# A change to a kernel

A Trainium2 kernel in Tile. Each change is traced through the code before it is run; then its result is given, and at the end why.

## The inputs

From the reference program:

~~~python
kernel_name = 'mk_gnn_preln_d1_gnn_r8_d8cb73'
_drawn_inputs = setup_inputs
def setup_inputs(seed: int=0):
    np.random.seed(seed)
    _w = jnp.asarray
    def _rec_inputs():
        import jax
        import jax.numpy as jnp
        _gk = jax.random.key(seed)
        x = -0.0001006 + 1 * jax.random.normal(jax.random.fold_in(_gk, 1), (12500, 48), jnp.float32)
        src = jax.random.randint(jax.random.fold_in(_gk, 2), (400000,), 0, 12500, jnp.int32)
        dst = jnp.minimum((12500 * jax.random.uniform(jax.random.fold_in(_gk, 3), (400000,)) ** 2.0).astype(jnp.int32), 99999)
        _o = jnp.argsort(dst, stable=True)
        src = src[_o]
        dst = dst[_o]
        edge_attr_32 = 0.000189758 + 1.00013 * jax.random.normal(jax.random.fold_in(_gk, 11), (400000, 32), jnp.float32)
        return (x, src, dst, edge_attr_32)
    x, src, dst, edge_attr_32 = _rec_inputs()
    def _L0_gnn_setup():
        import jax, jax.numpy as jnp
        import numpy as np
        N_NODES = 12500
        key = jax.random.key(seed)
        k1, k2, k3, k4, k5, k6 = jax.random.split(key, 6)
        node_dim, edge_dim, hidden = (48, 32, 128)
        E = 200000
        x = jax.random.normal(k1, (N_NODES, node_dim), dtype=jnp.float32)
        edge_index = jax.random.randint(k2, (2, E), 0, N_NODES, dtype=jnp.int64)
        edge_attr = jax.random.normal(k3, (E, edge_dim), dtype=jnp.float32)
        in_dim = 2 * node_dim + edge_dim
        s1 = 1.0 / np.sqrt(in_dim)
        s2 = 1.0 / np.sqrt(hidden)
        W1 = jax.random.uniform(k4, (in_dim, hidden), minval=-s1, maxval=s1, dtype=jnp.float32)
        b1 = jax.random.uniform(k5, (hidden,), minval=-s1, maxval=s1, dtype=jnp.float32)
        W2 = jax.random.uniform(k6, (hidden, node_dim), minval=-s2, maxval=s2, dtype=jnp.float32)
        b2 = jnp.zeros((node_dim,), dtype=jnp.float32)
        return {'x': x, 'edge_index': edge_index, 'edge_attr': edge_attr, 'W1': W1, 'b1': b1, 'W2': W2, 'b2': b2}
    _L0_gnn_all = _L0_gnn_setup()
    _L0_gnn_in = {k: v for k, v in _L0_gnn_all.items() if k in ('W1', 'b1', 'W2', 'b2')}
    del _L0_gnn_all
    return {'x': x, 'src': src, 'dst': dst, 'edge_attr_32': edge_attr_32, 'L0_gnn_W1': _L0_gnn_in['W1'], 'L0_gnn_b1': _L0_gnn_in['b1'], 'L0_gnn_W2': _L0_gnn_in['W2'], 'L0_gnn_b2': _L0_gnn_in['b2']}
def setup_inputs(seed=0):
    import zlib
    import numpy as np
    out = dict(_drawn_inputs(seed))
    spreads = {'L0_gnn_b2': (0.0, 0.1)}
    factors = {}
    for name, (base, spread) in spreads.items():
        noise = np.random.default_rng([zlib.crc32(name.encode()), seed]).standard_normal(out[name].shape)
        drawn = base * np.exp(spread * noise) if base else spread * noise
        out[name] = jnp.asarray(drawn.astype(out[name].dtype))
    for name, factor in factors.items():
        out[name] = (out[name] * factor).astype(out[name].dtype)
    return out
~~~

## The kernel

This version passes the check below. Parts that the changes do not touch are left out, as marked.

~~~python
from contextlib import ExitStack
import concourse.bass as bass
import concourse.tile as tile
from concourse import mybir
from concourse.masks import make_identity
from concourse._compat import with_exitstack
F32 = mybir.dt.float32
I32 = mybir.dt.int32
AF = mybir.ActivationFunctionType
ALU = mybir.AluOpType
AX = mybir.AxisListType
PSUM = bass.MemoryType.PSUM
DRAM = bass.MemoryType.DRAM
P = 128
N, D, DE, HID, E = 12500, 48, 32, 128, 400000
NR = 98
NPAD = P * NR
ROWS = 99 * P
NT = E // P
T = 8
CE = T * P
NCH = (NT + T - 1) // T
W = 80
GQ = 12
OFF = -(NCH - 3) % GQ
L = 1024
FAR = L - W
END_L = 4 * W
MID = FAR / 2
BLK = 512
STORE = 2
NOUT = NPAD + L
PIECES = 8
PIECE = NOUT // PIECES
FIRST = 8 * T
HALF = (W - 1) / 2
K = W + DE
I16 = mybir.dt.int16
U8 = mybir.dt.uint8
COLS = 1
ROWS0 = 1
END = NT // T
PARTS = (
    (True, 0, 24, 1), (True, 24, 18, 28), (True, 42, 12, 48),
    (False, 54, 28, 60), (False, 82, 32, 88),
)
PART = sum(n for _, _, n, _ in PARTS)
BASE = 120
RPART = 14
BT0 = 16512
SEG0 = 123424
SEG_SIZE = 8 * L
SEG, NEXT, SEG2 = 135, 136, 137
PLACE0 = 138
WIDTH = 140
SLOTS = (NCH + 2 + P - 1) // P
MOST = 32
def tiles_of(first, part):
    n = (END - first) * part // P
    return [first + (P * (j + 1) + part - 1) // part - 1 for j in range(n)]
BYCOLS = tiles_of(COLS, PART)
BYROWS = tiles_of(ROWS0, RPART)
EPS = 1e-5
G = 5
GTPI = 125
GNIT = NT // GTPI
GNACC = 4
def node_tables(nc, tc, keep, bt, x, ident, w1, b1, tab_a, tab_b, loads, most, check, rest):
    slices = [(0, 8), (8, 16), (24, 20), (44, 20), (64, 20), (84, 14)]
    ns = len(slices)
    x_v = x.rearrange("(p r) d -> p r d", p=P)
    tb_v = tab_b[:NPAD, :].rearrange("(p r) h -> p r h", p=P)
    ta_v = tab_a[:NPAD, :].rearrange("(p r) h -> p r h", p=P)
    with ExitStack() as es:
        node = es.enter_context(tc.tile_pool(name="node", bufs=3))
        ps_t = es.enter_context(tc.tile_pool(name="ps_t", bufs=3, space=PSUM))
        ps_n = es.enter_context(tc.tile_pool(name="ps_n", bufs=3, space=PSUM))
        ps_s = es.enter_context(tc.tile_pool(name="ps_s", bufs=1, space=PSUM))
        es.enter_context(tc.manual_schedule())
        eps = keep.tile([P, 1], F32, name="eps")
        nc.vector.memset(eps, EPS)
        wb = keep.tile([2 * D, 2, HID], F32, name="wb")
        wa = keep.tile([2 * D + 1, 2, HID], F32, name="wa")
        nc.vector.memset(wb, 0.0)
        nc.vector.memset(wa, 0.0)
        xs = []
        for j, (r0, rb) in enumerate(slices):
            t = keep.tile([P, rb, D], F32, name=f"xs{j}")
            nc.sync.dma_start(t, x_v[:, r0 : r0 + rb, :])
            xs.append(t)
        for k in range(2):
            nc.scalar.dma_start(wb[k * D : (k + 1) * D, k, :], w1[D : 2 * D, :])
        for k in range(2):
            nc.scalar.dma_start(wa[k * D : (k + 1) * D, k, :], w1[:D, :])
            nc.scalar.dma_start(wa[2 * D :, k, :], b1.rearrange("(o h) -> o h", o=1))
        first = keep.tile([P, 1], F32, name="first")
        nc.scalar.activation(first, eps, AF.Sqrt)
        hts = []
        for j, (r0, rb) in enumerate(slices):
            ht = keep.tile([2 * D + 1, rb // 2, P], F32, name=f"ht{j}")
            nc.gpsimd.memset(ht[2 * D :, :, :], 1.0)
            hts.append(ht)
        loads()
        each = ps_s.tile([P, 2, NR], F32, name="each")
        total, rstd = each[:, 0, :], each[:, 1, :]
        sqs = {}
        def centre(j):
            r0, rb = slices[j]
            h = xs[j]
            of = total[:, r0 : r0 + rb]
            nc.vector.tensor_reduce(of, h, AX.X, ALU.add)
            nc.vector.scalar_tensor_tensor(
                h, of.unsqueeze(2).to_broadcast([P, rb, D]), -1.0 / D, h,
                op0=ALU.mult, op1=ALU.add,
            )
            sqs[j] = node.tile([P, rb, D], F32, name="sq")
            nc.scalar.activation(sqs[j], h, AF.Square)
        def scale(j):
            r0, rb = slices[j]
            h = xs[j]
            of = rstd[:, r0 : r0 + rb]
            var = node.tile([P, rb], F32, name="var")
            nc.vector.tensor_reduce(var, sqs.pop(j), AX.X, ALU.add)
            std = node.tile([P, rb], F32, name="std")
            nc.scalar.activation(std, var, AF.Sqrt, bias=eps, scale=1.0 / D)
            nc.vector.reciprocal(of, std)
            nc.vector.tensor_mul(h, h, of.unsqueeze(2).to_broadcast([P, rb, D]))
        def turn(j):
            rb = slices[j][1]
            h = xs[j]
            for g in range(0, rb // 2, 4):
                n = min(4, rb // 2 - g)
                p_t = ps_t.tile([2 * D, 4, P], F32, name="p_t")
                for q in range(n):
                    nc.tensor.transpose(
                        p_t[:, q, :],
                        h[:, 2 * (g + q) : 2 * (g + q) + 2, :].rearrange("p r d -> p (r d)"),
                        ident,
                    )
                nc.scalar.activation(hts[j][: 2 * D, g : g + n, :], p_t[:, :n, :], AF.Relu)
        def table(j, wt, tv, dve):
            r0, rb = slices[j]
            rows = wt.shape[0]
            t = node.tile([P, rb, HID], F32, name="tab")
            for g in range(0, rb // 2, 2):
                n = min(2, rb // 2 - g)
                p_n = ps_n.tile([P, 2, 2 * HID], F32, name="p_n")
                for q in range(n):
                    nc.tensor.matmul(
                        p_n[:, q, :], hts[j][:rows, g + q, :],
                        wt.rearrange("k a h -> k (a h)"), start=True, stop=True,
                    )
                to = t[:, 2 * g : 2 * (g + n), :].rearrange("p r h -> p (r h)")
                of = p_n[:, :n, :].rearrange("p q h -> p (q h)")
                if dve and g % 4:
                    nc.vector.tensor_copy(to, of)
                else:
                    nc.scalar.copy(to, of)
            nc.sync.dma_start(tv[:, r0 : r0 + rb, :], t)
        def turned(j):
            r0, rb = slices[j]
            bt_v = bt.rearrange("h (p r) -> h p r", r=NR)
            for g in range(0, rb // 2, 4):
                n = min(4, rb // 2 - g)
                for k in range(2):
                    p_n = ps_n.tile([P, 2, 2 * HID], F32, name="p_n")
                    of = p_n.rearrange("h a b -> h (a b)")[:, : n * P]
                    nc.tensor.matmul(
                        of, wb[:, k, :],
                        hts[j][: 2 * D, g : g + n, :].rearrange("k q p -> k (q p)"),
                        start=True, stop=True,
                    )
                    r = r0 + 2 * g + k
                    to = bt_v[:, :, r : r + 2 * n - 1 : 2].rearrange("h p q -> h q p")
                    of = of.rearrange("h (q p) -> h q p", p=P)
                    if k:
                        nc.vector.tensor_copy(to, of)
                    else:
                        nc.scalar.copy(to, of)
        for i in range(ns + 3):
            if i < ns:
                centre(i)
            if 0 <= i - 1 < ns:
                scale(i - 1)
            if 0 <= i - 2 < ns:
                turn(i - 2)
            if i == ns + 1:
                most()
            if i == ns + 2:
                check()
            if 0 <= i - 3 < ns:
                table(i - 3, wb, tb_v, i >= ns)
        for j in range(ns):
            turned(j)
        for j in range(ns):
            table(j, wa, ta_v, True)
        rest()
def windows(nc, tc, gp, bt, ident, idx, x_t, tab_a, tab_b, dst, edge_t, w1, w2s, b2s, out_t):
    srci, rel, bw, wrow, last, degs = idx
    with ExitStack() as es:
        seg = es.enter_context(tc.tile_pool(name="segs", bufs=1))
        segs = [seg.tile([P, 2, L], F32, name=f"seg{k}") for k in range(2)]
        one = es.enter_context(tc.tile_pool(name="wone", bufs=1))
        ld = es.enter_context(tc.tile_pool(name="ld", bufs=3))
        gtp = es.enter_context(tc.tile_pool(name="gtp", bufs=3))
        wp = es.enter_context(tc.tile_pool(name="wp", bufs=3))
        ps_p = es.enter_context(tc.tile_pool(name="ps_p", bufs=2, space=PSUM))
        ps_g = es.enter_context(tc.tile_pool(name="ps_g", bufs=2, space=PSUM))
        ps_f = es.enter_context(tc.tile_pool(name="ps_f", bufs=1, space=PSUM))
        xp = es.enter_context(tc.tile_pool(name="xp", bufs=2))
        ps_w = es.enter_context(tc.tile_pool(name="ps_w", bufs=1, space=PSUM))
        wnum = ps_w.tile([P, W], F32, name="wnum")
        nc.vector.tensor_scalar_add(wnum, wrow, -HALF)
        bt8 = bt.bitcast(U8)
        for _, _, n, at in PARTS:
            nc.vector.tensor_scalar(
                last[:, :, at : at + n], last[:, :, at : at + n], 4, BT0,
                op0=ALU.mult, op1=ALU.add,
            )
        rows_at = slice(BASE, BASE + 1 + RPART)
# ... lines 221 to 238 left out
        for k in range(3):
            rhs = one.tile([P, HID], F32, name=f"rhs{k}")
# ... lines 241 to 245 left out
        def group(c):
            return divmod(c + OFF, GQ)
        def begin(g):
            return max(0, g * GQ - OFF)
        def numbers(c, at, n, engine):
            got = []
            for k in range(0, n, MOST):
                got += nc.values_load_multi_w_load_instructions(
                    last[c % P : c % P + 1, c // P, at + k : at + min(k + MOST, n)],
                    engines=[engine], min_val=0, max_val=1 << 23,
                    skip_runtime_bounds_check_because="numbers of nodes, and what is made of them",
                )[1]
            return got
        def node(n):
            return n.with_bounds(min_val=0, max_val=N - 1)
        def rows(c, nodes):
            for k, n in enumerate(nodes):
                e = (c - ROWS0) * RPART + k
                of = BYROWS[e // P]
                if of not in gss:
                    gss[of] = gtp.tile([P, HID], F32, name="gs")
                n = n.with_bounds(min_val=0, max_val=4 * HID * (N - 1))
                nc.sync.dma_start(
                    gss[of].bitcast(U8)[e % P : e % P + 1, :],
                    tab8[bass.ds(n, 4 * HID)].rearrange("(o h) -> o h", o=1),
                )
        regs = {}
        def load(c, part):
            dve, first, n, at = PARTS[part]
            n = max(0, min(n, len(BYCOLS) * P - ((c - COLS) * PART + first))) if c >= COLS else 0
            engine = mybir.EngineType.DVE if dve else mybir.EngineType.Activation
            if part == 0 and 2 <= c < NCH + 2:
                base, *nodes = numbers(c, at - 1, n + 1, engine)
                st[c - 2]["base"] = base
            else:
                nodes = numbers(c, at, n, engine) if n else []
            regs[c, part] = nodes
        def columns(c, part):
            dve, first, _, _ = PARTS[part]
            copy = nc.vector.tensor_copy if dve else nc.scalar.copy
            for k, at in enumerate(regs.pop((c, part), [])):
                j, e = divmod((c - COLS) * PART + first + k, P)
                of = BYCOLS[j]
                if of not in gts:
                    gts[of] = gtp.tile([HID, P], F32, name="gt")
                at = at.with_bounds(
                    min_val=BT0, max_val=BT0 + 4 * (N - 1), guaranteed_mod_val=0, out_of_modulus=4
                ) - BT0
                copy(gts[of][:, e : e + 1], bt8[:, bass.ds(at, 4)].bitcast(F32))
        def prepare(c):
            n = min(T, NT - c * T)
            at = c * CE
            m = max(0, min(RPART, len(BYROWS) * P - (c - ROWS0) * RPART)) if c >= ROWS0 else 0
            base, *nodes = numbers(c, BASE, 1 + m, mybir.EngineType.SP)
            rhs = rhss[c % 3]
            base = base.with_bounds(min_val=0, max_val=4 * HID * (N - 1))
            nc.sync.dma_start(
                rhs.bitcast(U8)[:W, :],
                taba8[bass.ds(base, 4 * HID * W)].rearrange("(w h) -> w h", w=W),
            )
            lhs = ld.tile([P, CE], F32, name="lhs")
            nc.sync.dma_start(lhs[W:K, : n * P], edge_t[:, at : at + n * P])
            row = ld.tile([W, CE], I16, name="row")
            nc.sync.dma_start(
                row[:, : n * P],
                dst[at : at + n * P].rearrange("(o e) -> o e", o=1).to_broadcast([W, n * P]),
            )
            st[c] = dict(n=n, rows=nodes)
            gb = gp.tile([P, T, HID], F32, name="gb")
            for t in range(n - (c in BYCOLS) - (c in BYROWS)):
                nc.gpsimd.indirect_dma_start(
                    out=gb[:, t, :], out_offset=None, in_=tab_b[:, :],
                    in_offset=bass.IndirectOffsetOnAxis(
                        ap=srci[:, c * T + t : c * T + t + 1], axis=0
                    ),
                )
            deg = degs[c % 3]
            nc.vector.tensor_scalar(
                lhs[:W, : n * P], row[:, : n * P], bw[:, c : c + 1], None,
                op0=ALU.is_equal, op1=ALU.add, accum_out=deg[:, :1],
            )
            load(c, 1)
            columns(c, 0)
            hot = wp.tile([P, T, W], F32, name="hot")
            nc.vector.tensor_tensor(
                hot[:, :n, :], wnum.unsqueeze(1).to_broadcast([P, n, W]),
                rel[:, c * T : c * T + n].unsqueeze(2).to_broadcast([P, n, W]), op=ALU.is_equal,
            )
            load(c, 2)
            st[c].update(rhs=rhs, lhs=lhs, gb=gb, deg=deg, hot=hot)
        def before(c):
            s = st[c]
            n = s["n"]
            pre = ps_p.tile([P, T, HID], F32, name="pre")
            for t in range(n):
                nc.tensor.matmul(
                    pre[:, t, :], s["lhs"][:K, t * P : (t + 1) * P], s["rhs"][:K, :],
                    start=True, stop=c not in BYCOLS or t < n - 1,
                )
            s["pre"], s["added"] = pre, n - (c in BYCOLS)
        def turned(c):
            if c in BYCOLS:
                s = st[c]
                nc.tensor.matmul(
                    s["pre"][:, s["n"] - 1, :], gts.pop(c), ident, start=False, stop=True
                )
        def hidden(c):
            s = st[c]
            n, m, pre = s["n"], s["added"], s["pre"]
            h = wp.tile([P, T, HID], F32, name="hid")
            g = m - (c in BYROWS)
            nc.vector.tensor_add(h[:, :g, :], pre[:, :g, :], s["gb"][:, :g, :])
            if g < m:
                nc.vector.tensor_add(h[:, g, :], pre[:, g, :], gss.pop(c))
            if m < n:
                nc.scalar.activation(h[:, m, :], pre[:, m, :], AF.Relu)
            nc.scalar.activation(h[:, :m, :], h[:, :m, :], AF.Relu)
            s["h"] = h
        def fold(c):
            s = st[c]
            n = s["n"]
            p_g = ps_g.tile([HID, 2, W], F32, name="p_g")
            for t in range(n):
                nc.tensor.matmul(
                    p_g[:, 0, :], s["h"][:, t, :], s["hot"][:, t, :], start=t == 0, stop=t == n - 1
                )
            nc.tensor.matmul(p_g[:, 1, :], s["deg"], ident[:W, :W], start=True, stop=True)
            s["p_g"] = p_g
        def add(c):
            s = st.pop(c)
            k = group(c)[0] % 2
            of = SEG0 + k * SEG_SIZE
            at = s["base"].with_bounds(
                min_val=of, max_val=of + 4 * FAR, guaranteed_mod_val=0, out_of_modulus=4
            ) - of
            to = segs[k].bitcast(U8)[:, :, bass.ds(at, 4 * W)].bitcast(F32)
            nc.vector.tensor_add(to, to, s["p_g"])
        xs = {}
        def segment_load(g):
            first, = numbers(begin(g), SEG, 1, mybir.EngineType.SP)
            xs[g] = xp.tile([D, L], F32, name="xseg")
            n = L if begin(g + 1) < NCH else END_L
            nc.sync.dma_start(xs[g][:, :n], x_t[:, bass.ds(node(first), n)])
        def segment_next(g):
            old, new = segs[g % 2], segs[(g + 1) % 2]
            if g > 0:
                for k in range(2):
                    nc.vector.memset(new[:, k, W:], 0.0)
            of, = numbers(begin(g), NEXT, 1, mybir.EngineType.DVE)
            nc.vector.tensor_copy(
                new[:, :, :W], old[:, :, bass.ds(of.with_bounds(min_val=0, max_val=FAR), W)]
            )
        def segment_sum(g, k, n):
            seg, s = segs[g % 2], slice(k * BLK, k * BLK + n)
            p_f = ps_f.tile([D, BLK], F32, name="p_f")
            nc.tensor.matmul(p_f[:, :n], w2s, seg[:, 0, s], start=True, stop=False)
            nc.tensor.matmul(p_f[:, :n], b2s[:1, :], seg[:1, 1, s], start=False, stop=True)
            nc.vector.tensor_add(xs[g][:, s], xs[g][:, s], p_f[:, :n])
        def segment_store(g, n):
            first, = numbers(begin(g), SEG, 1, mybir.EngineType.SP)
            nc.sync.dma_start(out_t[:, bass.ds(node(first), n)], xs.pop(g)[:, :n])
# ... lines 407 to 445 left out
def general(nc, tc, bt, ident, x_t, tab_a, tab_b, src_it, dst_it, dst, edge_t, w1, w2s, b2s,
            accs, out_t):
    with ExitStack() as es:
        one = es.enter_context(tc.tile_pool(name="gone", bufs=1))
        idxp = es.enter_context(tc.tile_pool(name="gidx", bufs=2))
        chp = es.enter_context(tc.tile_pool(name="gch", bufs=2))
        gp = es.enter_context(tc.tile_pool(name="gg", bufs=3))
        wp = es.enter_context(tc.tile_pool(name="gw", bufs=2))
        ps_p = es.enter_context(tc.tile_pool(name="g_p", bufs=2, space=PSUM))
        ps_g = es.enter_context(tc.tile_pool(name="g_g", bufs=1, space=PSUM))
        ps_m = es.enter_context(tc.tile_pool(name="g_m", bufs=1, space=PSUM))
        before = one.tile([P, P], F32, name="before")
# ... lines 458 to 464 left out
        spare = one.tile([P, 1], F32, name="spare")
        nc.gpsimd.iota(spare, pattern=[[0, 1]], base=NPAD, channel_multiplier=1,
                       allow_small_or_imprecise_dtypes=True)
        w1e = one.tile([DE, HID], F32, name="w1e")
        nc.scalar.dma_start(w1e, w1[2 * D :, :])
        zeros = one.tile([P, ROWS // P * D], F32, name="zeros")
# ... lines 471 to 473 left out
        with tc.For_i(0, GNIT, 1) as it:
            srci = idxp.tile([P, GTPI], I32, name="gsrci")
            nc.sync.dma_start(srci, src_it[bass.ds(it * P, P), :])
            dsti = idxp.tile([P, GTPI], I32, name="gdsti")
            nc.sync.dma_start(dsti, dst_it[bass.ds(it * P, P), :])
            to_spare = idxp.tile([P, GTPI], F32, name="to_spare")
            nc.vector.tensor_scalar(to_spare, dsti, -1.0, spare, op0=ALU.mult, op1=ALU.add)
            for g in range(GTPI // G):
                at = it * (GTPI * P) + g * G * P
                edges = chp.tile([DE, G * P], F32, name="gedges")
                nc.sync.dma_start(edges, edge_t[:, bass.ds(at, G * P)])
                rows = chp.tile([P, G, P], I32, name="grows")
# ... lines 486 to 490 left out
                ga = gp.tile([P, G, HID], F32, name="gga")
                gb = gp.tile([P, G, HID], F32, name="ggb")
# ... lines 493 to 500 left out
                same = wp.tile([P, G, P], F32, name="same")
# ... lines 502 to 505 left out
                again = wp.tile([P, G, P], F32, name="again")
                nc.vector.tensor_mul(again, same, before.unsqueeze(1).to_broadcast([P, G, P]))
                dup = wp.tile([P, G], F32, name="dup")
                nc.vector.tensor_reduce(dup, again, AX.X, ALU.max)
                nc.vector.tensor_mul(dup, dup, to_spare[:, cols])
                dest = wp.tile([P, G], I32, name="dest")
                nc.vector.tensor_tensor(dest, dup, dsti[:, cols], op=ALU.add)
                pre = ps_p.tile([P, G, HID], F32, name="gpre")
# ... lines 514 to 517 left out
                h = wp.tile([P, G, HID], F32, name="ghid")
# ... lines 519 to 521 left out
                p_g = ps_g.tile([HID, G, P], F32, name="gp_g")
                for t in range(G):
                    nc.tensor.matmul(p_g[:, t, :], h[:, t, :], same[:, t, :], start=True, stop=True)
                agg = wp.tile([HID, G, P], F32, name="gagg")
                nc.scalar.copy(agg, p_g)
                p_m = ps_m.tile([P, G, D], F32, name="gp_m")
# ... lines 528 to 530 left out
                msg = wp.tile([P, G, D], F32, name="gmsg")
# ... lines 532 to 539 left out
        with tc.tile_pool(name="gfin", bufs=1) as fin, tc.tile_pool(
            name="g_f", bufs=1, space=PSUM
        ) as ps_f:
            for r0 in range(0, NR, 14):
                s = slice(r0, r0 + 14)
                got = []
                for k in range(GNACC):
                    a = fin.tile([P, 14, D], F32, name=f"a{k}")
# ... lines 548 to 554 left out
                for r in range(14):
                    p_f = ps_f.tile([D, P], F32, name="p_f")
# ... lines 557 to 580 left out
):
    nc = tc.nc
    first = ctx.enter_context(tc.tile_pool(name="first", bufs=1))
    bt = first.tile([HID, NPAD], F32, name="bt")
    const = ctx.enter_context(tc.tile_pool(name="const", bufs=1))
    dram = ctx.enter_context(tc.tile_pool(name="dram", bufs=1, space=DRAM))
    tab_a = dram.tile([ROWS, HID], F32, name="tab_a")
    tab_b = dram.tile([NPAD, HID], F32, name="tab_b")
    accs = [dram.tile([ROWS, D], F32, name=f"acc{k}") for k in range(GNACC)]
    ident = const.tile([P, P], F32, name="ident")
    make_identity(nc, ident)
    w2s = const.tile([HID, D], F32, name="w2s")
    b2s = const.tile([P, D], F32, name="b2s")
    zrow = const.tile([P, HID], F32, name="zrow")
    nc.gpsimd.memset(zrow, 0.0)
    wrow = const.tile([P, W], F32, name="wrow")
    nc.gpsimd.iota(wrow, pattern=[[1, W]], base=0, channel_multiplier=0,
                   allow_small_or_imprecise_dtypes=True)
    wcol = const.tile([P, 1], F32, name="wcol")
    nc.gpsimd.iota(wcol, pattern=[[0, 1]], base=0, channel_multiplier=1,
                   allow_small_or_imprecise_dtypes=True)
    srci = const.tile([P, NT], I32, name="srci")
    rel = const.tile([P, NT], F32, name="rel")
    bw = const.tile([W, NCH], F32, name="bw")
    flag = const.tile([1, 1], I32, name="flag")
    last = const.tile([P, SLOTS, WIDTH], I32, name="last")
    degs = []
    for k in range(3):
        deg = const.tile([W, P], F32, name=f"deg{k}")
        nc.gpsimd.memset(deg, 0.0)
        degs.append(deg)
    gp = ctx.enter_context(tc.tile_pool(name="gp", bufs=6))
    with tc.tile_pool(name="keep", bufs=1) as keep, tc.tile_pool(
        name="ps_c", bufs=1, space=PSUM
    ) as ps_c:
        def loads():
            nc.sync.dma_start(dsts, dst_cols)
            nc.sync.dma_start(b0f, first_f.rearrange("(o c) -> o c", o=1).to_broadcast([P, NCH]))
            nc.sync.dma_start(far, places)
            nc.sync.dma_start(srci[:, :FIRST], src_cols[:, :FIRST])
            nc.sync.dma_start(last, src_last)
            nc.sync.dma_start(tab_a[NPAD:, :], zrow)
            nc.gpsimd.tensor_scalar_add(b0f, b0f, HALF)
            full = NT // T
            nc.gpsimd.tensor_tensor(
                rel[:, : full * T].rearrange("p (c t) -> p c t", t=T),
                dsts[:, : full * T].rearrange("p (c t) -> p c t", t=T),
                b0f[:, :full].unsqueeze(2).to_broadcast([P, full, T]), op=ALU.subtract,
            )
            if NT > full * T:
                nc.gpsimd.tensor_tensor(
                    rel[:, full * T :], dsts[:, full * T :],
                    b0f[:, full:].to_broadcast([P, NT - full * T]), op=ALU.subtract,
                )
            nc.gpsimd.tensor_tensor(dsts, rel, rel, op=ALU.mult)
            nc.gpsimd.tensor_tensor(off[:, :2, :], far[:, 1:3, :], far[:, :2, :], op=ALU.subtract)
            nc.gpsimd.tensor_tensor(off[:, 2, :], off[:, 0, :], off[:, 1, :], op=ALU.add)
            nc.gpsimd.tensor_tensor(off[:, 3, :], off[:, 0, :], far[:, 3, :], op=ALU.add)
            nc.gpsimd.tensor_scalar_add(off, off, -MID)
            nc.gpsimd.tensor_tensor(far, off, off, op=ALU.mult)
            spare = keep.tile([P, D], F32, name="spare")
            nc.gpsimd.indirect_dma_start(
                out=spare, out_offset=None, in_=x[:, :],
                in_offset=bass.IndirectOffsetOnAxis(ap=srci[:, :1], axis=0),
            )
        def rest():
            nc.sync.dma_start(w2s, w2)
            nc.sync.dma_start(b2s, b2.rearrange("(o d) -> o d", o=1).to_broadcast([P, D]))
            nc.sync.dma_start(srci[:, FIRST:], src_cols[:, FIRST:])
        furthest = keep.tile([P, 1], F32, name="furthest")
        widest = keep.tile([P, 1], F32, name="widest")
        far = keep.tile([P, 4, SLOTS], F32, name="far")
        off = keep.tile([P, 4, SLOTS], F32, name="off")
        def most():
            nc.vector.tensor_reduce(furthest, dsts, AX.X, ALU.max)
            nc.vector.tensor_reduce(
                widest, far.rearrange("p k c -> p (k c)"), AX.X, ALU.max
            )
            nc.vector.tensor_scalar(furthest, furthest, HALF * HALF, None, op0=ALU.is_gt)
            nc.vector.tensor_scalar(widest, widest, MID * MID, None, op0=ALU.is_gt)
            nc.vector.tensor_tensor(furthest, furthest, widest, op=ALU.max)
        def check():
            p_c = ps_c.tile([1, P], F32, name="p_c")
            nc.tensor.transpose(p_c, furthest, ident)
            out_of = keep.tile([1, 1], F32, name="out_of")
            nc.vector.tensor_reduce(out_of, p_c, AX.X, ALU.max)
            nc.vector.tensor_scalar(flag, out_of, 0.5, None, op0=ALU.is_gt)
            nc.vector.tensor_scalar_add(wcol, wcol, -HALF)
            nc.vector.tensor_scalar(bw, b0f[:W, :], wcol[:W, :], None, op0=ALU.add)
        dsts = keep.tile([P, NT], F32, name="dsts")
        b0f = keep.tile([P, NCH], F32, name="b0f")
        node_tables(nc, tc, keep, bt, x, ident, w1, b1, tab_a, tab_b, loads, most, check, rest)
    outside = nc.values_load(flag[:1, :1], min_val=0, max_val=1)
    with tc.If(outside == 0) as cmp:
        windows(nc, tc, gp, bt, ident, (srci, rel, bw, wrow, last, degs), x_t, tab_a, tab_b, dst16, edge_t,
                w1, w2s, b2s, out_t)
    with cmp.Else():
        general(nc, tc, bt, ident, x_t, tab_a, tab_b, src_it, dst_it, dst, edge_t, w1, w2s, b2s,
                accs, out_t)
def kernel(x, src, dst, edge_attr_32, L0_gnn_W1, L0_gnn_b1, L0_gnn_W2, L0_gnn_b2):
    import numpy as np
    import concourse.bacc as bacc
    from concourse.bass_utils import run_bass_kernel_spmd
    src, dst = np.asarray(src), np.asarray(dst)
    def by_lane(idx):
        a = idx.reshape(GNIT, GTPI, P).transpose(0, 2, 1)
        return np.ascontiguousarray(a).reshape(GNIT * P, GTPI)
    by_tile = src.reshape(NT, P)
    numbers = np.zeros((SLOTS * P, WIDTH), np.int32)
    first = dst[::CE]
    of = (np.arange(NCH) + OFF) // GQ
    seg = first[np.maximum(of * GQ - OFF, 0)]
    nxt = first[np.minimum(of * GQ - OFF + GQ, NCH - 1)]
    numbers[2 : NCH + 2, PARTS[0][3] - 1] = first
    numbers[2 : NCH + 2, SEG2] = seg
    numbers[2 : NCH + 2, PLACE0] = SEG0 + of % 2 * SEG_SIZE
    numbers[:NCH, BASE] = first
    numbers[:NCH, SEG] = seg
# ... lines 699 to 701 left out
    for _, k, n, at in PARTS:
        numbers[COLS : COLS + len(cols), at : at + n] = cols[:, k : k + n]
    in_rows = np.array(BYROWS) * T + T - 1 - np.isin(BYROWS, BYCOLS)
    rows = by_tile[in_rows].reshape(-1)
    rows = np.pad(rows, (0, -len(rows) % RPART)).reshape(-1, RPART)
    numbers[ROWS0 : ROWS0 + len(rows), BASE + 1 : BASE + 1 + RPART] = rows
    last = np.ascontiguousarray(numbers.reshape(SLOTS, P, WIDTH).transpose(1, 0, 2))
# ... lines 709 to 732 left out
    args = [
        nc.dram_tensor(f"in_{k}", a.shape, mybir.dt.from_np(a.dtype), kind="ExternalInput").ap()
        for k, a in arrays.items()
    ]
    args.append(nc.dram_tensor("out_x", (D, NOUT), F32, kind="ExternalOutput").ap())
# ... lines 738 to 742 left out
~~~

## The check

Each version is built for the chip and then run in the instruction-level simulator with its race detector on. The run must end, and the outputs must be finite and agree with the reference within bounds. A version can fail by a data race, a semaphore race, a deadlock, NaN or inf, wrong values, a read of memory that it has not written, or a refusal by the build. The simulator fills memory that was never written with NaN and refuses most reads of bytes that still belong to an earlier tile. Tile gives a tile its slot at its first write; tiles of one tag take their slots in the order in which the code first writes them, while other ready work may be reordered; a deadlock over slots is found when the kernel is built.

## Change 1, to the kernel above

~~~diff
--- before.py
+++ after.py
@@ -32,12 +32,15 @@
 NOUT = NPAD + L
 PIECES = 8
 PIECE = NOUT // PIECES
-FIRST = 8 * T
+XC = 5
+XD = 64
+XSLICES = ((0, 16), (16, 16), (32, 8))
+FIRST = 16 * T
 HALF = (W - 1) / 2
 K = W + DE
 I16 = mybir.dt.int16
 U8 = mybir.dt.uint8
-COLS = 1
+COLS = XC
 ROWS0 = 1
 END = NT // T
 PARTS = (
@@ -48,7 +51,7 @@
 BASE = 120
 RPART = 14
 BT0 = 16512
-SEG0 = 123424
+SEG0 = 134176
 SEG_SIZE = 8 * L
 SEG, NEXT, SEG2 = 135, 136, 137
 PLACE0 = 138
@@ -65,59 +68,76 @@
 GTPI = 125
 GNIT = NT // GTPI
 GNACC = 4
-def node_tables(nc, tc, keep, bt, x, ident, w1, b1, tab_a, tab_b, loads, most, check, rest):
+def node_tables(nc, tc, keep, bt, x, srci, src_cols, ident, w1, b1, wb, tab_a, tab_b, xh, loads,
+                most, check, rest):
     slices = [(0, 8), (8, 16), (24, 20), (44, 20), (64, 20), (84, 14)]
     ns = len(slices)
+    nx = len(XSLICES)
     x_v = x.rearrange("(p r) d -> p r d", p=P)
     tb_v = tab_b[:NPAD, :].rearrange("(p r) h -> p r h", p=P)
     ta_v = tab_a[:NPAD, :].rearrange("(p r) h -> p r h", p=P)
     with ExitStack() as es:
         node = es.enter_context(tc.tile_pool(name="node", bufs=3))
-        ps_t = es.enter_context(tc.tile_pool(name="ps_t", bufs=3, space=PSUM))
-        ps_n = es.enter_context(tc.tile_pool(name="ps_n", bufs=3, space=PSUM))
+        tabs = es.enter_context(tc.tile_pool(name="tabs", bufs=3))
+        ps_t = es.enter_context(tc.tile_pool(name="ps_t", bufs=2, space=PSUM))
+        ps_n = es.enter_context(tc.tile_pool(name="ps_n", bufs=2, space=PSUM))
         ps_s = es.enter_context(tc.tile_pool(name="ps_s", bufs=1, space=PSUM))
         es.enter_context(tc.manual_schedule())
+        nc.sync.dma_start(srci[:, :FIRST], src_cols[:, :FIRST])
         eps = keep.tile([P, 1], F32, name="eps")
         nc.vector.memset(eps, EPS)
-        wb = keep.tile([2 * D, 2, HID], F32, name="wb")
-        wa = keep.tile([2 * D + 1, 2, HID], F32, name="wa")
-        nc.vector.memset(wb, 0.0)
-        nc.vector.memset(wa, 0.0)
-        xs = []
+        wa = keep.tile([P, HID], F32, name="wa")
+        xs, sizes, at = [], [], []
         for j, (r0, rb) in enumerate(slices):
-            t = keep.tile([P, rb, D], F32, name=f"xs{j}")
-            nc.sync.dma_start(t, x_v[:, r0 : r0 + rb, :])
+            t = keep.tile([P, rb, XD], F32, name=f"xs{j}")
+            nc.sync.dma_start(t[:, :, :D], x_v[:, r0 : r0 + rb, :])
             xs.append(t)
-        for k in range(2):
-            nc.scalar.dma_start(wb[k * D : (k + 1) * D, k, :], w1[D : 2 * D, :])
-        for k in range(2):
-            nc.scalar.dma_start(wa[k * D : (k + 1) * D, k, :], w1[:D, :])
-            nc.scalar.dma_start(wa[2 * D :, k, :], b1.rearrange("(o h) -> o h", o=1))
+            sizes.append(rb)
+            at.append(r0)
+        for j, (t0, n) in enumerate(XSLICES):
+            t = keep.tile([P, n, XD], F32, name=f"xg{j}")
+            for k in range(n):
+                nc.gpsimd.indirect_dma_start(
+                    out=t[:, k, :D], out_offset=None, in_=x[:, :],
+                    in_offset=bass.IndirectOffsetOnAxis(
+                        ap=srci[:, t0 + k : t0 + k + 1], axis=0
+                    ),
+                )
+            xs.append(t)
+            sizes.append(n)
+            at.append(NR + t0)
+        for t in xs:
+            nc.vector.memset(t[:, :, D:], 1.0)
+        for k in range(0, P, XD):
+            nc.scalar.dma_start(wb[k : k + D, :], w1[D : 2 * D, :])
+        for k in range(0, P, XD):
+            nc.scalar.dma_start(wa[k : k + D, :], w1[:D, :])
+            nc.scalar.dma_start(wa[k + D : k + D + 1, :], b1.rearrange("(o h) -> o h", o=1))
         first = keep.tile([P, 1], F32, name="first")
         nc.scalar.activation(first, eps, AF.Sqrt)
-        hts = []
-        for j, (r0, rb) in enumerate(slices):
-            ht = keep.tile([2 * D + 1, rb // 2, P], F32, name=f"ht{j}")
-            nc.gpsimd.memset(ht[2 * D :, :, :], 1.0)
-            hts.append(ht)
+        hts = [
+            keep.tile([P, rb // 2, P], F32, name=f"ht{j}") for j, (_, rb) in enumerate(slices)
+        ] + list(xh)
         loads()
-        each = ps_s.tile([P, 2, NR], F32, name="each")
+        each = ps_s.tile([P, 2, NR + XC * T], F32, name="each")
         total, rstd = each[:, 0, :], each[:, 1, :]
         sqs = {}
         def centre(j):
-            r0, rb = slices[j]
-            h = xs[j]
+            r0, rb = at[j], sizes[j]
+            h = xs[j][:, :, :D]
             of = total[:, r0 : r0 + rb]
             nc.vector.tensor_reduce(of, h, AX.X, ALU.add)
             nc.vector.scalar_tensor_tensor(
                 h, of.unsqueeze(2).to_broadcast([P, rb, D]), -1.0 / D, h,
                 op0=ALU.mult, op1=ALU.add,
             )
-            sqs[j] = node.tile([P, rb, D], F32, name="sq")
+            sqs[j] = hts[j].rearrange("p q e -> p (q e)")[:, : rb * D].rearrange(
+                "p (r d) -> p r d", d=D
+            )
             nc.scalar.activation(sqs[j], h, AF.Square)
         def scale(j):
-            r0, rb = slices[j]
-            h = xs[j]
+            r0, rb = at[j], sizes[j]
+            h = xs[j][:, :, :D]
             of = rstd[:, r0 : r0 + rb]
             var = node.tile([P, rb], F32, name="var")
             nc.vector.tensor_reduce(var, sqs.pop(j), AX.X, ALU.add)
@@ -126,76 +146,86 @@
             nc.vector.reciprocal(of, std)
             nc.vector.tensor_mul(h, h, of.unsqueeze(2).to_broadcast([P, rb, D]))
         def turn(j):
-            rb = slices[j][1]
+            rb = sizes[j]
             h = xs[j]
             for g in range(0, rb // 2, 4):
                 n = min(4, rb // 2 - g)
-                p_t = ps_t.tile([2 * D, 4, P], F32, name="p_t")
+                p_t = ps_t.tile([P, 4, P], F32, name="p_t")
                 for q in range(n):
                     nc.tensor.transpose(
                         p_t[:, q, :],
                         h[:, 2 * (g + q) : 2 * (g + q) + 2, :].rearrange("p r d -> p (r d)"),
                         ident,
                     )
-                nc.scalar.activation(hts[j][: 2 * D, g : g + n, :], p_t[:, :n, :], AF.Relu)
-        def table(j, wt, tv, dve):
+                nc.scalar.activation(hts[j][:, g : g + n, :], p_t[:, :n, :], AF.Relu)
+        def table(j, wt, rows, tv, dve):
             r0, rb = slices[j]
-            rows = wt.shape[0]
-            t = node.tile([P, rb, HID], F32, name="tab")
-            for g in range(0, rb // 2, 2):
-                n = min(2, rb // 2 - g)
-                p_n = ps_n.tile([P, 2, 2 * HID], F32, name="p_n")
+            t = tabs.tile([P, rb, HID], F32, name="tab")
+            t_v = t.rearrange("p (q k) h -> p k q h", k=2)
+            for g in range(0, rb // 2, 4):
+                n = min(4, rb // 2 - g)
+                p_n = ps_n.tile([P, 2, 4, HID], F32, name="p_n")
                 for q in range(n):
-                    nc.tensor.matmul(
-                        p_n[:, q, :], hts[j][:rows, g + q, :],
-                        wt.rearrange("k a h -> k (a h)"), start=True, stop=True,
-                    )
-                to = t[:, 2 * g : 2 * (g + n), :].rearrange("p r h -> p (r h)")
-                of = p_n[:, :n, :].rearrange("p q h -> p (q h)")
-                if dve and g % 4:
-                    nc.vector.tensor_copy(to, of)
-                else:
-                    nc.scalar.copy(to, of)
+                    for k in range(2):
+                        part = slice(k * XD, k * XD + rows)
+                        nc.tensor.matmul(
+                            p_n[:, k, q, :], hts[j][part, g + q, :], wt[part, :],
+                            start=True, stop=True,
+                        )
+                for k in range(2):
+                    if dve and k:
+                        nc.vector.tensor_copy(t_v[:, k, g : g + n, :], p_n[:, k, :n, :])
+                    else:
+                        nc.scalar.copy(t_v[:, k, g : g + n, :], p_n[:, k, :n, :])
             nc.sync.dma_start(tv[:, r0 : r0 + rb, :], t)
         def turned(j):
             r0, rb = slices[j]
             bt_v = bt.rearrange("h (p r) -> h p r", r=NR)
             for g in range(0, rb // 2, 4):
                 n = min(4, rb // 2 - g)
+                p_n = ps_n.tile([P, 2, 4, P], F32, name="p_n")
                 for k in range(2):
-                    p_n = ps_n.tile([P, 2, 2 * HID], F32, name="p_n")
-                    of = p_n.rearrange("h a b -> h (a b)")[:, : n * P]
+                    part = slice(k * XD, k * XD + D)
                     nc.tensor.matmul(
-                        of, wb[:, k, :],
-                        hts[j][: 2 * D, g : g + n, :].rearrange("k q p -> k (q p)"),
+                        p_n[:, k, :n, :].rearrange("h q p -> h (q p)"), wb[part, :],
+                        hts[j][part, g : g + n, :].rearrange("k q p -> k (q p)"),
                         start=True, stop=True,
                     )
+                for k in range(2):
                     r = r0 + 2 * g + k
                     to = bt_v[:, :, r : r + 2 * n - 1 : 2].rearrange("h p q -> h q p")
-                    of = of.rearrange("h (q p) -> h q p", p=P)
                     if k:
-                        nc.vector.tensor_copy(to, of)
+                        nc.vector.tensor_copy(to, p_n[:, k, :n, :])
                     else:
-                        nc.scalar.copy(to, of)
+                        nc.scalar.copy(to, p_n[:, k, :n, :])
         for i in range(ns + 3):
-            if i < ns:
+            if i <= ns:
                 centre(i)
-            if 0 <= i - 1 < ns:
+            if 0 <= i - 1 <= ns:
                 scale(i - 1)
-            if 0 <= i - 2 < ns:
+            if 0 <= i - 2 <= ns:
                 turn(i - 2)
             if i == ns + 1:
                 most()
             if i == ns + 2:
                 check()
             if 0 <= i - 3 < ns:
-                table(i - 3, wb, tb_v, i >= ns)
+                table(i - 3, wb, D, tb_v, i >= ns)
+        for j in range(ns):
+            table(j, wa, D + 1, ta_v, True)
+            if j == ns - 2:
+                centre(ns + 1)
+        scale(ns + 1)
+        turn(ns + 1)
         for j in range(ns):
             turned(j)
-        for j in range(ns):
-            table(j, wa, ta_v, True)
+            if j == ns - 2:
+                centre(ns + 2)
+        scale(ns + 2)
+        turn(ns + 2)
         rest()
-def windows(nc, tc, gp, bt, ident, idx, x_t, tab_a, tab_b, dst, edge_t, w1, w2s, b2s, out_t):
+def windows(nc, tc, gp, bt, ident, idx, xh, wb, x_t, tab_a, tab_b, dst, edge_t, w1, w2s, b2s,
+            out_t):
     srci, rel, bw, wrow, last, degs = idx
     with ExitStack() as es:
         seg = es.enter_context(tc.tile_pool(name="segs", bufs=1))
@@ -311,8 +341,8 @@
                 dst[at : at + n * P].rearrange("(o e) -> o e", o=1).to_broadcast([W, n * P]),
             )
             st[c] = dict(n=n, rows=nodes)
-            gb = gp.tile([P, T, HID], F32, name="gb")
-            for t in range(n - (c in BYCOLS) - (c in BYROWS)):
+            gb = gp.tile([P, T, HID], F32, name="gb") if c >= XC else None
+            for t in range(n - (c in BYCOLS) - (c in BYROWS) if c >= XC else 0):
                 nc.gpsimd.indirect_dma_start(
                     out=gb[:, t, :], out_offset=None, in_=tab_b[:, :],
                     in_offset=bass.IndirectOffsetOnAxis(
@@ -340,8 +370,16 @@
             for t in range(n):
                 nc.tensor.matmul(
                     pre[:, t, :], s["lhs"][:K, t * P : (t + 1) * P], s["rhs"][:K, :],
-                    start=True, stop=c not in BYCOLS or t < n - 1,
-                )
+                    start=True, stop=c >= XC and (c not in BYCOLS or t < n - 1),
+                )
+                if c < XC:
+                    tile_of = c * T + t
+                    j = max(k for k, (t0, _) in enumerate(XSLICES) if t0 <= tile_of)
+                    q, k = divmod(tile_of - XSLICES[j][0], 2)
+                    part = slice(k * XD, k * XD + D)
+                    nc.tensor.matmul(
+                        pre[:, t, :], xh[j][part, q, :], wb[part, :], start=False, stop=True
+                    )
             s["pre"], s["added"] = pre, n - (c in BYCOLS)
         def turned(c):
             if c in BYCOLS:
@@ -353,6 +391,10 @@
             s = st[c]
             n, m, pre = s["n"], s["added"], s["pre"]
             h = wp.tile([P, T, HID], F32, name="hid")
+            s["h"] = h
+            if c < XC:
+                nc.scalar.activation(h[:, :n, :], pre[:, :n, :], AF.Relu)
+                return
             g = m - (c in BYROWS)
             nc.vector.tensor_add(h[:, :g, :], pre[:, :g, :], s["gb"][:, :g, :])
             if g < m:
@@ -360,7 +402,6 @@
             if m < n:
                 nc.scalar.activation(h[:, m, :], pre[:, m, :], AF.Relu)
             nc.scalar.activation(h[:, :m, :], h[:, :m, :], AF.Relu)
-            s["h"] = h
         def fold(c):
             s = st[c]
             n = s["n"]
@@ -609,40 +650,18 @@
         deg = const.tile([W, P], F32, name=f"deg{k}")
         nc.gpsimd.memset(deg, 0.0)
         degs.append(deg)
+    wb = const.tile([P, HID], F32, name="wb")
+    xh = [const.tile([P, n // 2, P], F32, name=f"xh{j}") for j, (_, n) in enumerate(XSLICES)]
     gp = ctx.enter_context(tc.tile_pool(name="gp", bufs=6))
     with tc.tile_pool(name="keep", bufs=1) as keep, tc.tile_pool(
         name="ps_c", bufs=1, space=PSUM
     ) as ps_c:
         def loads():
-            nc.sync.dma_start(dsts, dst_cols)
             nc.sync.dma_start(b0f, first_f.rearrange("(o c) -> o c", o=1).to_broadcast([P, NCH]))
+            nc.sync.dma_start(rel, dst_cols)
             nc.sync.dma_start(far, places)
-            nc.sync.dma_start(srci[:, :FIRST], src_cols[:, :FIRST])
             nc.sync.dma_start(last, src_last)
             nc.sync.dma_start(tab_a[NPAD:, :], zrow)
-            nc.gpsimd.tensor_scalar_add(b0f, b0f, HALF)
-            full = NT // T
-            nc.gpsimd.tensor_tensor(
-                rel[:, : full * T].rearrange("p (c t) -> p c t", t=T),
-                dsts[:, : full * T].rearrange("p (c t) -> p c t", t=T),
-                b0f[:, :full].unsqueeze(2).to_broadcast([P, full, T]), op=ALU.subtract,
-            )
-            if NT > full * T:
-                nc.gpsimd.tensor_tensor(
-                    rel[:, full * T :], dsts[:, full * T :],
-                    b0f[:, full:].to_broadcast([P, NT - full * T]), op=ALU.subtract,
-                )
-            nc.gpsimd.tensor_tensor(dsts, rel, rel, op=ALU.mult)
-            nc.gpsimd.tensor_tensor(off[:, :2, :], far[:, 1:3, :], far[:, :2, :], op=ALU.subtract)
-            nc.gpsimd.tensor_tensor(off[:, 2, :], off[:, 0, :], off[:, 1, :], op=ALU.add)
-            nc.gpsimd.tensor_tensor(off[:, 3, :], off[:, 0, :], far[:, 3, :], op=ALU.add)
-            nc.gpsimd.tensor_scalar_add(off, off, -MID)
-            nc.gpsimd.tensor_tensor(far, off, off, op=ALU.mult)
-            spare = keep.tile([P, D], F32, name="spare")
-            nc.gpsimd.indirect_dma_start(
-                out=spare, out_offset=None, in_=x[:, :],
-                in_offset=bass.IndirectOffsetOnAxis(ap=srci[:, :1], axis=0),
-            )
         def rest():
             nc.sync.dma_start(w2s, w2)
             nc.sync.dma_start(b2s, b2.rearrange("(o d) -> o d", o=1).to_broadcast([P, D]))
@@ -652,7 +671,27 @@
         far = keep.tile([P, 4, SLOTS], F32, name="far")
         off = keep.tile([P, 4, SLOTS], F32, name="off")
         def most():
-            nc.vector.tensor_reduce(furthest, dsts, AX.X, ALU.max)
+            nc.vector.tensor_scalar_add(b0f, b0f, HALF)
+            full = NT // T
+            nc.vector.tensor_tensor(
+                rel[:, : full * T].rearrange("p (c t) -> p c t", t=T),
+                rel[:, : full * T].rearrange("p (c t) -> p c t", t=T),
+                b0f[:, :full].unsqueeze(2).to_broadcast([P, full, T]), op=ALU.subtract,
+            )
+            if NT > full * T:
+                nc.vector.tensor_tensor(
+                    rel[:, full * T :], rel[:, full * T :],
+                    b0f[:, full:].to_broadcast([P, NT - full * T]), op=ALU.subtract,
+                )
+            nc.vector.tensor_reduce(ends[:, 0:1], rel, AX.X, ALU.max)
+            nc.vector.tensor_reduce(ends[:, 1:2], rel, AX.X, ALU.min)
+            nc.vector.tensor_tensor(ends, ends, ends, op=ALU.mult)
+            nc.vector.tensor_reduce(furthest, ends, AX.X, ALU.max)
+            nc.vector.tensor_tensor(off[:, :2, :], far[:, 1:3, :], far[:, :2, :], op=ALU.subtract)
+            nc.vector.tensor_tensor(off[:, 2, :], off[:, 0, :], off[:, 1, :], op=ALU.add)
+            nc.vector.tensor_tensor(off[:, 3, :], off[:, 0, :], far[:, 3, :], op=ALU.add)
+            nc.vector.tensor_scalar_add(off, off, -MID)
+            nc.vector.tensor_tensor(far, off, off, op=ALU.mult)
             nc.vector.tensor_reduce(
                 widest, far.rearrange("p k c -> p (k c)"), AX.X, ALU.max
             )
@@ -667,13 +706,14 @@
             nc.vector.tensor_scalar(flag, out_of, 0.5, None, op0=ALU.is_gt)
             nc.vector.tensor_scalar_add(wcol, wcol, -HALF)
             nc.vector.tensor_scalar(bw, b0f[:W, :], wcol[:W, :], None, op0=ALU.add)
-        dsts = keep.tile([P, NT], F32, name="dsts")
+        ends = keep.tile([P, 2], F32, name="ends")
         b0f = keep.tile([P, NCH], F32, name="b0f")
-        node_tables(nc, tc, keep, bt, x, ident, w1, b1, tab_a, tab_b, loads, most, check, rest)
+        node_tables(nc, tc, keep, bt, x, srci, src_cols, ident, w1, b1, wb, tab_a, tab_b, xh, loads,
+                    most, check, rest)
     outside = nc.values_load(flag[:1, :1], min_val=0, max_val=1)
     with tc.If(outside == 0) as cmp:
-        windows(nc, tc, gp, bt, ident, (srci, rel, bw, wrow, last, degs), x_t, tab_a, tab_b, dst16, edge_t,
-                w1, w2s, b2s, out_t)
+        windows(nc, tc, gp, bt, ident, (srci, rel, bw, wrow, last, degs), xh, wb, x_t, tab_a, tab_b, dst16,
+                edge_t, w1, w2s, b2s, out_t)
     with cmp.Else():
         general(nc, tc, bt, ident, x_t, tab_a, tab_b, src_it, dst_it, dst, edge_t, w1, w2s, b2s,
                 accs, out_t)
~~~

### Trace

1. Hunks in order.
- Constants: `XC=5`, `XD=64`, `XSLICES`, `FIRST=128`, `COLS=5` (moves `BYCOLS`), `SEG0=134176`.
- `node_tables` head: pool `tabs`, `ps_t` and `ps_n` at 2 bufs, the first `srci` load moved up, `xs` rows padded to 64, 40 gathers into `xg0..2`, pads set to 1.0, `wb`/`wa` at partitions 0 and 64, `each` widened to 138, squares kept inside `hts`.
- `turn`/`table`/`turned`: 128-partition transposes, two-bank `p_n`, matmuls on rows 0.. and 64.., three extra slices.
- `prepare`/`before`/`hidden`: no `gb` for c<5; a second matmul from `xh` into `pre`.
- Entry: `wb`, `xh` in `const`; `dsts` and `spare` removed; index arithmetic moved to VectorE in `most`; new `ends`.

2. Is `SEG0` the address of `segs`? Old sum: 16512 + `bt` 50176 + `const` (512+192+192+512+320+32+12512+12512+1568+32+2240+1536 = 32160) + `gp` 6×4096 = 123424, equal to the old constant. Added: `wb` 512, `xh` 4096+4096+2048 = 10752 in all. 123424+10752 = 134176, the new constant. `bt` is still first, so `BT0` holds.

3. SBUF in the node phase. Room: 229376−134176 = 95200 bytes. `keep`: eps 32, `wa` 512, `xs` 98×256 = 25088, `xg` 40×256 = 10240, first 32, `ht` 49×512 = 25088, furthest and widest 64, far and off 128, ends 32, `b0f` 1568, out_of 32: 62816. `node`: var and std 2×3×96 = 576. `tabs` 3×10240 = 30720. Total 94112, so 1088 bytes remain below 224 KiB. The printed tiles of `windows` come to about 68 KB and those of `general` to about 82 KB, both under 95200.

4. PSUM. `ps_c` 1 bank, `ps_t` 2×1, `ps_n` 2×2 (`[P,2,4,128]` fp32 is 4 KiB), `each` 2×138×4 = 1104 bytes, 1 bank. That makes 8 of 8. `each` is touched by VectorE only, at columns up to 98+32+8 = 138.

5. First writers. `srci[:, :FIRST]` is loaded before the gathers, which read columns 0..39. Columns `:D` of each `xs` come from a DMA and `t[:, :, D:]` from the memset, so the transposes of `p (r d)`, 2×64 = 128 wide, read written bytes only. `wb` has partitions 0..47 and 64..111 written; `table(..., wb, D, ...)`, `turned` and `before` read `k*XD : k*XD+48`. `wa` has 0..48 and 64..112 written and is read with `rows = D+1`. Row 48 of `hts` is Relu(1.0) = 1, which multiplies `b1`. The removed zero memsets cover nothing that is still read.

6. Does `sqs` inside `hts[j]` get overwritten early? It needs rb×48 of rb×64 columns. `centre(j)` writes it, `scale(j)` reads it in the `tensor_reduce`, and `turn(j)` overwrites it later; its Relu follows transposes that read `h` after the `tensor_mul` of `scale`. Loop with ns=6: `centre(6)` at i=6, `scale(6)` at i=7, `turn(6)` at i=8. Slices 7 and 8 run centre, scale, turn after the loop. All nine `hts` end up holding transposed data, `xh` included.

7. Layout of `table`. `p_t[:, q, :]` holds row 2(g+q)+k on partitions 64k... `t_v` is `p (q k) h -> p k q h`, so `t_v[:, k, g+q]` is row 2(g+q)+k. For rb=20: g=0,4,8 with n=4,4,2; for rb=14: n=4,3. Every row of `t` is written before its store. `p_n[:, k]` is one whole bank, so row tile 0 writes the first bank and row tile 64 the second; with `dve` set, ScalarE reads k=0 and VectorE k=1, again separate banks. `turned` uses the same split with at most 512 columns and `r = r0+2g+k` in steps of 2.

8. Do chunks 0..4 meet the special lists? `BYCOLS`: PART=114, n = 385×114//128 = 342, first entry 5+241//114−1 = 6, last 5+384−1 = 388. `BYROWS` starts at 1+141//14−1 = 10. Neither has an entry below 5, so the early `return` in `hidden` leaves no `gts` or `gss` tile unconsumed, and `s["h"]` is set before it. For c=2..4 `load(c,0)` has n=0 and still fetches `base` with count 1. The host lines forming `cols` and the main loop of `windows` are left out; the printed host lines use `COLS` and `BYCOLS` by name.

9. The new matmul in `before`. c=0,t=0: j=0,q=0,k=0. c=2,t=1: tile 17, j=1,q=0,k=1. c=4,t=7: tile 39, j=2,q=3,k=1, inside `xh2` of 4 pairs. `xh[j][part,q,:]` is 48×128 with the edge lane as column, so the output is edge×HID, the quantity `gb` supplied, formed by the same normalise, Relu and `wb` as `tab_b`. Written-bits: `start=True` for tile t clears the bank's bits and sets its own 128 columns, and the `start=False` matmul follows at once on those columns, so it adds. Earlier tiles in the bank are complete by then and keep their data.

10. Do row tiles collide in one bank of `pre`? Tiles t=0..3 share a bank, and the TensorE sequence is K=112 on rows 0..111, K=48 on rows 0..47, K=112, K=48 on rows 64..111. The Trainium skill, "PSUM — Partial Sum Buffer", warns that writes from different row tiles of one tiling mode into one bank collide. Here the two 48-row matmuls are never neighbours: a 112-row matmul covering both row ranges stands between them. The Trainium skill, "TensorE: Matmul & The Clock Gate", states that matmuls start and end in program order and ties overlap to differing row groups. Each neighbouring pair here shares row groups. Whether the detector counts the 112-row matmul as a separator, the Trainium skill does not say; this stays a possible fault, not a shown one.

11. `most`. `rel` (fp32, like `dsts`) now takes `dst_cols` directly and is reduced by `b0f` in place, after `b0f` gains `HALF` on the same engine; `check` at i=8 reads `b0f` after `most` at i=7. The larger of max² and min² per partition equals the former maximum of `rel`². `ends[:,0:1]` and `ends[:,1:2]` are both written before the square. `off` rows 0..3 are written before the add. All inputs start at partition 0. The removed GpSimd arithmetic carried waits on these tiles, which the moved instructions now take.

12. Slots and hangs. The gathers depend only on the first sync DMA; the VectorE memsets can at most be held behind them. `tab`, `p_n` and `p_t` slots are each freed by a store or copy written before the next tile of the tag is first written, so no cycle forms.

13. Weighing. No fault certain on every schedule was found: addresses, banks, first writes and indices agree. Possible faults, in the order met: a build refusal for space, with 1088 bytes spare; then a bank conflict in `pre`. The riskiest new access is `matmul(pre[:, t, :], xh[j][part, q, :], wb[part, :], start=False, stop=True)`, closed by the `lhs[:K]` matmul issued before each one. The forecast is a pass, with moderate confidence.

Verdict before the run: it passes the check (chance of passing: 62 in 100).

### Result

The version failed with a data race.

~~~text
PsumBankConflict: PSUM bank conflict (core 0): PE WRITE(pre_1028) and the earlier PE WRITE(pre_1028) both use PSUM bank 0, partitions 0-31, and nothing orders them: the earlier instruction is PE instruction #296 and engine PE is only synchronized with PE instructions through #294. PSUM collision: two Tensor Engine matmuls from different row tiles (stationary operands at SBUF partitions 0 and 64, tiling mode 64x128) write the same PSUM bank quadrant (partitions 0-127 and 0-127) without ordering. The PE array runs different row tiles of one tiling mode concurrently; on trn2 this is NRT error 1004 (PSUM_COLLISION) at 4 or more fp32 columns per matmul and silently wrong sums at 1-2 columns.
Prior Instruction I-1030 :  PE Matmult out=[dt.float32@pre_1028_set:[[1024, 128], [1, 128]]] in=[dt.float32@wb_94_set:[[128, 48], [1, 128]], dt.float32@xh0_95_set:[[1024, 48], [1, 128]]] start_tensor_calc=False stop_tensor_calc=True tile_size=(64, 128) tile_position=(0, 0) 
Current Instruction I-1032 :  PE Matmult out=[dt.float32@pre_1028_set+128:[[1024, 128], [1, 128]]] in=[dt.float32@wb_94_set+8192:[[128, 48], [1, 128]], dt.float32@xh0_95_set+65536:[[1024, 48], [1, 128]]] start_tensor_calc=False stop_tensor_calc=True tile_size=(64, 128) tile_position=(64, 0) 
~~~

## Trying a fix

Step 10 named this. `I-1030` (#296) is tile 0's matmul at rows 0; `I-1032`, columns +128, is tile 1's at row 64. Both hit bank 0 of `pre_1028`; the K=112 matmul between does not order them. Each row tile needs its own bank, in `before` and `fold`.

~~~diff
--- before.py
+++ after.py
@@ -364,4 +364,6 @@
             load(c, 2)
             st[c].update(rhs=rhs, lhs=lhs, gb=gb, deg=deg, hot=hot)
+        def slot(c, t):
+            return t % 2 * (T // 2) + t // 2 if c < XC else t
         def before(c):
             s = st[c]
@@ -370,5 +372,5 @@
             for t in range(n):
                 nc.tensor.matmul(
-                    pre[:, t, :], s["lhs"][:K, t * P : (t + 1) * P], s["rhs"][:K, :],
+                    pre[:, slot(c, t), :], s["lhs"][:K, t * P : (t + 1) * P], s["rhs"][:K, :],
                     start=True, stop=c >= XC and (c not in BYCOLS or t < n - 1),
                 )
@@ -379,5 +381,6 @@
                     part = slice(k * XD, k * XD + D)
                     nc.tensor.matmul(
-                        pre[:, t, :], xh[j][part, q, :], wb[part, :], start=False, stop=True
+                        pre[:, slot(c, t), :], xh[j][part, q, :], wb[part, :],
+                        start=False, stop=True
                     )
             s["pre"], s["added"] = pre, n - (c in BYCOLS)
@@ -409,5 +412,6 @@
             for t in range(n):
                 nc.tensor.matmul(
-                    p_g[:, 0, :], s["h"][:, t, :], s["hot"][:, t, :], start=t == 0, stop=t == n - 1
+                    p_g[:, 0, :], s["h"][:, slot(c, t), :], s["hot"][:, t, :],
+                    start=t == 0, stop=t == n - 1
                 )
             nc.tensor.matmul(p_g[:, 1, :], s["deg"], ident[:W, :W], start=True, stop=True)
~~~

For c<5, even tiles take slots 0..3, the first bank, and odd tiles slots 4..7, the second; `XSLICES` starts and `c * T` are even, so each bank meets one 64-row tile. Reuse of `pre` waits for the Relu. `hidden` keeps slot order, and `fold` pairs each slot with its own `hot`. No space is added. What remains is a fault hidden behind this one, in the left-out loop or in values. Chance of passing: 84 in 100.

The patched version passed the check.

The pass confirms that separate banks for the two row tiles satisfy the race detector and that outputs agree with the reference; the patched version was not run on a chip. It cures the fault: `slot` puts row tile 0 in the first bank of `pre` and row tile 64 in the second. It gives up no part of the change; only the tile order within `pre` and `hid` differs for c<5. In `fold` no bank had to change: its matmuls all take operands starting at partition 0, and only the index into `h` follows the new order. No other printed place needs mending.

## Why change 1 failed

The rule, from the message and the Trainium skill, "PSUM — Partial Sum Buffer": different row tiles of one tiling mode must not write one bank quadrant unless software orders them. Program order with a 112-row matmul in between is not such ordering for the checker. Before the change, the printed matmuls into `pre` all started at partition 0, so there was no second row tile to collide. Message and skill agree that a collision of two row tiles harms a chip's result; no chip run is shown for a pair with a 112-row matmul in between.

The trace in hindsight. Step 10 found the right pair and bank, then excused it: "a 112-row matmul covering both row ranges stands between them". It took an instruction in between, plus program order, for separation. The TensorE page it cited shows row-tile matmuls overlapping while starting and ending in order, so order gives no exclusion, and the PSUM page leaves this synchronisation to software. Step 10 still called the fault possible, yet step 13 called the access "closed by the `lhs[:K]` matmul" and said that banks agree. Step 9 rested on the same error: "Earlier tiles in the bank are complete by then" is what the message denies, since nothing orders `I-1030` before `I-1032`.

The printed code showed the contrast: `table` and `turned` give each k its own bank through `p_n[:, k]`, while `pre[:, t, :]` mixes k=0 and k=1 in one bank. Step 13 rightly called this matmul the riskiest access. The numbers of steps 2, 3, 8 and 9 recount correctly.

To carry over. When a change adds matmuls that fall in different row tiles of one tiling mode, such as operands starting at partitions 0 and 64, map each output slice to its PSUM bank and quadrants. Where two row tiles write the same bank and quadrant, give each its own bank or make the later one wait for the earlier one's completion. Program order on TensorE, even with another matmul in between, is not ordering that the checker accepts between two row tiles of one tiling mode.
